# A change to a kernel

A Trainium2 kernel in Tile. Each change is traced through the code before it is run; then its result is given, and at the end why.

## The inputs

From the reference program:

~~~python
kernel_name = 'mk_conv_attn_hybrid_d2_conv_nchw96_e6d9df'
~~~

The reference program's inputs, by name, type and shape:

~~~text
x: float32 [8, 96, 64, 64]
L0_conv_norm_w: float32 [96]
L0_conv_norm_b: float32 [96]
L0_conv_in_proj_w: float32 [384, 96]
L0_conv_in_proj_b: float32 [384]
L0_conv_conv_w: float32 [192, 1, 3, 3]
L0_conv_conv_b: float32 [192]
L0_conv_x_proj_w: float32 [4, 38, 192]
L0_conv_dt_proj_w: float32 [4, 192, 6]
L0_conv_dt_proj_b: float32 [4, 192]
L0_conv_A_log: float32 [4, 192, 16]
L0_conv_Ds: float32 [4, 192]
L0_conv_out_norm_w: float32 [192]
L0_conv_out_norm_b: float32 [192]
L0_conv_out_proj_w: float32 [96, 192]
L0_conv_out_proj_b: float32 [96]
L1_attn_Wqkv: float32 [96, 288]
L1_attn_bqkv: float32 [288]
L1_attn_Wff: float32 [96, 96]
L1_attn_bff: float32 [96]
L1_ffn_W1: float32 [384, 96]
L1_ffn_b1: float32 [384]
L1_ffn_W2: float32 [96, 384]
L1_ffn_b2: float32 [96]
~~~

## The kernel

This version passes the check below.

~~~python
from contextlib import ExitStack
import numpy as np
import concourse.bass as bass
import concourse.tile as tile
from concourse import mybir
from concourse._compat import with_exitstack
from concourse.masks import make_identity
F32 = mybir.dt.float32
F16 = mybir.dt.float16
BF16 = mybir.dt.bfloat16
F8 = mybir.dt.float8e5
AF = mybir.ActivationFunctionType
ALU = mybir.AluOpType
PSUM = bass.MemoryType.PSUM
DRAM = bass.MemoryType.DRAM
DIM = 96
DI = 192
NS = 16
RK = 6
KD = 4
HH = 64
L = HH * HH
F = 512
NCH = L // F
ROWS = F // HH
HID = 384
TC = 128
NT = L // TC
NR = 4
NI = 12
SEG = TC + 1
W6 = 6 * SEG
HQ = TC // 4
LOGEXP = "natural_log_exp_and_others"
@with_exitstack
def vss_attn_ffn(ctx: ExitStack, tc: tile.TileContext, a: dict):
    nc = tc.nc
    x, out = a["x"], a["out"]
    npair = x.shape[0] // 2
    const = ctx.enter_context(tc.tile_pool(name="const", bufs=1))
    dram = ctx.enter_context(tc.tile_pool(name="scratch", bufs=2, space=DRAM))
    def load(name, shape, dtype=F32, part=None):
        t = const.tile(shape, dtype, name=f"c_{name}")
        nc.sync.dma_start(t if part is None else t[part], a[name])
        return t
    nc.scalar.preload_act_table_set(LOGEXP)
    ident = const.tile([128, 128], F32, name="ident")
    make_identity(nc, ident)
    eps5 = const.tile([128, 1], F32, name="eps5")
    nc.vector.memset(eps5, 1e-5)
    gmat = load("gmat", [DIM, DIM])
    c96 = load("c96", [DIM, DIM])
    j96 = load("j96", [DIM, DIM])
    hmask = load("hmask", [DIM, DIM])
    j192 = const.tile([DIM, DIM], F32, name="j192")
    nc.sync.dma_start(j192, a["j192"][0:DIM, 0, 0:DIM])
    c192 = const.tile([DIM, 2, DIM], F32, name="c192")
    nc.sync.dma_start(c192[:, 0], a["c192"][0:DIM, 0, 0:DIM])
    nc.vector.tensor_scalar(c192[:, 1], j192, -1.0, None, ALU.mult)
    nw = load("nw", [DIM, 1])
    nb = load("nb", [DIM, 1])
    winT = load("winT", [DIM, 2 * DI])
    inb = const.tile([128, 2], F32, name="inb")
    nc.sync.dma_start(inb, a["inb"][:, 0])
    convw = load("convw", [128, 2, 9])
    convb = load("convb", [128, 2])
    dtb = load("dtb", [128, KD, 2])
    xw = const.tile([128, KD, 3, 76], F32, name="xw")
    dtw = const.tile([128, KD, 3, 128], F32, name="dtw")
    for k in range(KD):
        nc.sync.dma_start(xw[:, k, :, 0:32], a["xw"][k, :, 0, :, 0:32])
        nc.sync.dma_start(xw[:, k, :, 32:64], a["xw"][k, :, 1, :, 0:32])
        nc.sync.dma_start(xw[:, k, :, 64:76], a["xw"][k, :, 0, :, 32:44])
        nc.sync.dma_start(dtw[64:76, k], a["dtw"][k])
    def cut(name, v, *rest):
        t = const.tile([DIM, 2, *rest], F32, name=f"c_{name}")
        nc.sync.dma_start(t[:, 0], v[0:DIM, 0])
        nc.sync.dma_start(t[0:32, 1], v[DIM:128, 0])
        nc.sync.dma_start(t[32:DIM, 1], v[0:64, 1])
        return t
    ds = cut("ds", a["ds"], KD)
    onw = cut("onw", a["onw"].unsqueeze(2), 1)
    onb = cut("onb", a["onb"].unsqueeze(2), 1)
    woT = cut("woT", a["woT"], DIM)
    inz = cut("inz", a["inb"][:, 1].unsqueeze(2), 1)
    outb = load("outb", [DIM, 1])
    wkv = load("wkv", [DIM + 1, 2 * DIM])
    wqT = load("wqT", [DIM, DIM + 1])
    wff = load("wff", [DIM, DIM])
    bff = load("bff", [DIM + 1, DIM], part=slice(DIM, DIM + 1))
    dsum = const.tile([DIM, 2], F32, name="dsum")
    nc.vector.tensor_reduce(dsum, ds, mybir.AxisListType.X, ALU.add)
    ad = dram.tile([KD, DI, NS], F32, name="ad", bufs=1)
    awd = dram.tile([KD, 128, 16, 128], F32, name="awd", bufs=1)
    with tc.tile_pool(name="aprep", bufs=1) as wp:
        am = wp.tile([128, KD, 2, NS], F32, name="am")
        nc.sync.dma_start(am, a["alog"])
        nc.scalar.activation(am, am, AF.Exp)
        nc.vector.tensor_scalar(am, am, -1.0, None, ALU.mult)
        for k in range(KD):
            nc.sync.dma_start(ad[k, 0:128], am[:, k, 0])
            nc.sync.dma_start(ad[k, 128:DI], am[0:64, k, 1])
        for k in range(KD):
            aw = wp.tile([128, 16, 128], F32, name="awp", bufs=4)
            nc.gpsimd.memset(aw, 0.0)
            for m in range(8):
                for r in range(NR):
                    c0 = 48 * (m % 4) + NI * r
                    t = aw[4 * m + r :: 32, r::4, NS * m : NS * m + NS]
                    v = ad[k, c0 : c0 + NI].rearrange("(q e) n -> q e n", e=3)
                    nc.sync.dma_start(t[:, 0:3], v)
                    nc.sync.dma_start(t[0::2, 3], v[1::2, 0])
            nc.sync.dma_start(awd[k], aw)
    w1q = const.tile([DIM, HID], F8, name="w1q")
    w2q = const.tile([128, 3, DIM], F8, name="w2q")
    b1q = const.tile([128, 3], F32, name="b1q")
    b2q = const.tile([DIM, 1], F32, name="b2q")
    with tc.tile_pool(name="wprep", bufs=1) as wp:
        w1 = wp.tile([DIM, HID], F32, name="w1")
        nc.sync.dma_start(w1, a["w1T"])
        nc.vector.tensor_copy(w1q, w1, saturate=False)
        w2 = wp.tile([128, 3, DIM], F32, name="w2")
        nc.sync.dma_start(w2, a["w2T"])
        nc.vector.tensor_copy(w2q, w2, saturate=False)
        b1 = wp.tile([128, 3], F32, name="b1")
        nc.sync.dma_start(b1, a["b1"])
        b18 = wp.tile([128, 3], F8, name="b18")
        nc.vector.tensor_copy(b18, b1, saturate=False)
        nc.vector.tensor_copy(b1q, b18)
        b2 = wp.tile([DIM, 1], F32, name="b2")
        nc.sync.dma_start(b2, a["b2"])
        b28 = wp.tile([DIM, 1], F8, name="b28")
        nc.vector.tensor_copy(b28, b2, saturate=False)
        nc.vector.tensor_copy(b2q, b28)
    def half(T):
        return 1 if T == 2 else 0
    def front(pair, xi, zs, ybuf):
        with ExitStack() as st:
            p1 = st.enter_context(tc.tile_pool(name="p1", bufs=1))
            tmp = st.enter_context(tc.tile_pool(name="p1t", bufs=2))
            ps = st.enter_context(tc.tile_pool(name="p1ps", bufs=4, space=PSUM))
            diag = p1.tile([128, 2, 9, 128], F32, name="diag")
            for j in range(2):
                for t in range(9):
                    nc.vector.tensor_scalar(
                        diag[:, j, t, :], ident, convw[:, j, t : t + 1], None, ALU.mult
                    )
            pad = [t.rearrange("p (h w) -> p h w", w=HH + 2) for t in ybuf]
            for t in ybuf:
                nc.gpsimd.memset(t, 0.0)
            xts = []
            for b in range(2):
                xt = p1.tile([DIM, L], F32, name="xt", bufs=2)
                xts.append(xt)
                nc.sync.dma_start(xt, x[2 * pair + b])
                bst = tmp.tile([DIM, NCH, 6], F32, name="bst")
                for c in range(NCH):
                    nc.vector.bn_stats(bst[:, c, :], xt[:, bass.ts(c, F)])
                mv = tmp.tile([DIM, 2], F32, name="mv")
                nc.vector.bn_aggr(mv, bst.rearrange("p c s -> p (c s)"))
                gps = ps.tile([128, F], F32, name="gps", tag="ps")
                nc.tensor.matmul(gps[:DIM, 0:1], gmat, mv[:, 0:1], start=True, stop=True)
                gm = tmp.tile([DIM, 1], F32, name="gm")
                nc.vector.tensor_copy(gm, gps[:DIM, 0:1])
                gd = tmp.tile([DIM, 1], F32, name="gd")
                nc.vector.tensor_tensor(gd, mv[:, 0:1], gm, ALU.subtract)
                gv = tmp.tile([DIM, 1], F32, name="gv")
                nc.vector.scalar_tensor_tensor(gv, gd, gd, mv[:, 1:2], ALU.mult, ALU.add)
                vps = ps.tile([128, F], F32, name="vps", tag="ps")
                nc.tensor.matmul(vps[:DIM, 0:1], gmat, gv, start=True, stop=True)
                gr = tmp.tile([DIM, 1], F32, name="gr")
                nc.scalar.activation(gr, vps[:DIM, 0:1], AF.Ln, bias=eps5[:DIM])
                nc.scalar.activation(gr, gr, AF.Exp, scale=-0.5)
                nc.vector.tensor_scalar(xt, xt, gm, gr, ALU.subtract, ALU.mult)
                for c in range(NCH):
                    cs = bass.ts(c, F)
                    cps = ps.tile([128, F], F32, name="cps", tag="ps")
                    nc.tensor.matmul(cps[:DIM], c96, xt[:, cs], start=True, stop=True)
                    sq = tmp.tile([DIM, F], F32, name="sq")
                    nc.scalar.activation(sq, cps[:DIM], AF.Square)
                    vp = ps.tile([128, F], F32, name="vp", tag="ps")
                    nc.tensor.matmul(vp[:DIM], j96, sq, start=True, stop=True)
                    rs = tmp.tile([DIM, F], F32, name="rs")
                    nc.scalar.activation(rs, vp[:DIM], AF.Ln, bias=eps5[:DIM])
                    nc.scalar.activation(rs, rs, AF.Exp, scale=-0.5)
                    nc.vector.tensor_tensor(xt[:, cs], cps[:DIM], rs, ALU.mult)
                    nc.vector.tensor_scalar(xt[:, cs], xt[:, cs], nw, nb, ALU.mult, ALU.add)
            for b in range(2):
                xt = xts[b]
                lo = slice(64 * b, 64 * b + 64)
                for c in range(NCH):
                    cs = bass.ts(c, F)
                    r0 = c * ROWS
                    pm = ps.tile([128, F], F32, name="pm", tag="ps")
                    nc.tensor.matmul(pm, winT[:, 0:128], xt[:, cs], start=True, stop=True)
                    pl = ps.tile([128, F], F32, name="pl", tag="ps")
                    nc.tensor.matmul(pl[lo], winT[:, 128:DI], xt[:, cs], start=True, stop=True)
                    nc.scalar.activation(
                        pad[b][:, r0 + 1 : r0 + 1 + ROWS, 1 : HH + 1],
                        pm.rearrange("p (h w) -> p h w", w=HH),
                        AF.Identity, bias=inb[:, 0:1],
                    )
                    nc.scalar.activation(
                        pad[2][lo, r0 + 1 : r0 + 1 + ROWS, 1 : HH + 1],
                        pl[lo].rearrange("p (h w) -> p h w", w=HH),
                        AF.Identity, bias=inb[lo, 1:2],
                    )
                    zt = tmp.tile([DIM, 2, F], F32, name="zt")
                    for g in range(2):
                        pz = ps.tile([128, F], F32, name="pz", tag="ps")
                        nc.tensor.matmul(
                            pz[:DIM], winT[:, DI + g * DIM : DI + (g + 1) * DIM], xt[:, cs],
                            start=True, stop=True,
                        )
                        nc.scalar.activation(
                            zt[:, g], pz[:DIM], AF.Silu, bias=inz[:, g]
                        )
                    nc.sync.dma_start(zs[b, :, :, cs].rearrange("g p l -> p g l"), zt)
            for T in range(3):
                for c in range(NCH):
                    r0 = c * ROWS
                    pc = ps.tile([128, F], F32, name="pc", tag="ps")
                    for t in range(9):
                        dy, dx = divmod(t, 3)
                        nc.tensor.matmul(
                            pc, diag[:, half(T), t, :],
                            pad[T][:, r0 + dy : r0 + dy + ROWS, dx : dx + HH],
                            start=(t == 0), stop=(t == 8),
                        )
                    nc.scalar.activation(
                        xi[T][:, bass.ts(c, F)], pc, AF.Silu, bias=convb[:, half(T) : half(T) + 1]
                    )
    def spread(dst, T, src):
        if T < 2:
            nc.sync.dma_start(dst(DI * T, 128), src)
        else:
            for b in range(2):
                nc.sync.dma_start(dst(DI * b + 128, 64), src[64 * b : 64 * b + 64])
    def prepare(xi, us, dl, du, bs, cs_):
        with ExitStack() as st:
            tmp = st.enter_context(tc.tile_pool(name="p2", bufs=3))
            ps = st.enter_context(tc.tile_pool(name="p2ps", bufs=3, space=PSUM))
            pd = st.enter_context(tc.tile_pool(name="p2pd", bufs=4, space=PSUM))
            for T in range(3):
                spread(lambda o, n: us[o : o + n], T, xi[T])
            dlv = dl.rearrange("k c s r i t -> k c (s r i) t")
            duv = du.rearrange("k c s r i t -> k c (s r i) t")
            for o in range(2):
                for c in range(NCH):
                    cs = bass.ts(c, F)
                    if o == 0:
                        u = [t[:, cs] for t in xi]
                    else:
                        u = []
                        for T in range(3):
                            ut = tmp.tile([128, F], F32, name=f"u{T}", bufs=2)
                            nc.gpsimd.tensor_copy(
                                ut.rearrange("p (w h) -> p w h", h=HH),
                                xi[T].rearrange("p (h w) -> p w h", w=HH)[:, bass.ts(c, ROWS), :],
                            )
                            u.append(ut)
                    for k in (o, o + 2):
                        pt = ps.tile([128, F], F32, name="pt")
                        for T in range(3):
                            nc.tensor.matmul(
                                pt[:76], xw[:, k, T], u[T], start=(T == 0), stop=(T == 2)
                            )
                        S = tmp.tile([128, F], F32, name="S")
                        nc.scalar.activation(S[:76], pt[:76], AF.Copy)
                        nc.sync.dma_start(bs[k, :, cs], S[0:32])
                        nc.sync.dma_start(cs_[k, :, cs], S[32:64])
                        for T in range(3):
                            pq = pd.tile([128, F], F32, name="pq")
                            nc.tensor.matmul(
                                pq, dtw[64:76, k, T], S[64:76], start=True, stop=True
                            )
                            d = tmp.tile([128, F], F32, name="delta")
                            nc.scalar.activation(
                                d, pq, AF.Softplus, bias=dtb[:, k, half(T) : half(T) + 1]
                            )
                            q = tmp.tile([128, F], F32, name="du")
                            nc.vector.tensor_tensor(q, d, u[T], ALU.mult)
                            j = slice(c * F // TC, (c + 1) * F // TC)
                            for v, t in ((dlv, d), (duv, q)):
                                spread(
                                    lambda o, n: v[k, j, o : o + n].rearrange("j p t -> p j t"),
                                    T, t.rearrange("p (j t) -> p j t", t=TC),
                                )
            nc.scalar.preload_act_table_set(LOGEXP)
    def scan(dl, du, bs, cs_, ys):
        with ExitStack() as st:
            st.enter_context(tc.manual_schedule())
            one = st.enter_context(tc.tile_pool(name="s1", bufs=1))
            wk = st.enter_context(tc.tile_pool(name="s2", bufs=2))
            ring = st.enter_context(tc.tile_pool(name="s4", bufs=4))
            pp = st.enter_context(tc.tile_pool(name="sps", bufs=1, space=PSUM))
            da = [pp.tile([128, 2 * F], F32, name=f"da{i}") for i in range(3)]
            yp = [pp.tile([128, F], F32, name=f"yp{i}") for i in range(2)]
            cw = [one.tile([128, 8, TC], F32, name=f"cw{i}") for i in range(3)]
            for t in da + yp:
                nc.vector.memset(t, 0.0)
            for t in cw:
                nc.vector.memset(t, 0.0)
            steps = []
            for k in range(KD):
                order = range(NT) if k < 2 else range(NT - 1, -1, -1)
                steps += [(k, c, i == 0) for i, c in enumerate(order)]
            N = len(steps)
            aw, dm, bt, dut, dbu, hs, yev = {}, {}, {}, {}, {}, {}, {}
            def load(s):
                if s >= N:
                    return
                k, c, first = steps[s]
                ts = bass.ts(c, TC)
                if first:
                    aw[k] = wk.tile([128, 16, 128], F32, name="aw")
                    nc.sync.dma_start(aw[k], awd[k])
                dm[s] = wk.tile([128, 4, TC], F32, name="dm")
                v = dl[k, c].rearrange("s r (q e) t -> q (s r) e t", q=4)
                nc.sync.dma_start(
                    dm[s][:, 0:3].rearrange("p e t -> p (e t)"),
                    v.rearrange("q p e t -> q p (e t)"),
                )
                for q in (0, 2):
                    nc.sync.dma_start(dm[s][32 * q : 32 * q + 32, 3], v[q + 1, :, 0])
                bt[s] = wk.tile([128, TC], F32, name="bt")
                for b in range(2):
                    nc.sync.dma_start(
                        bt[s][64 * b : 64 * b + 64],
                        bs[k, NS * b : NS * b + NS, ts].unsqueeze(0).to_broadcast([4, NS, TC]),
                    )
                for m in range(8):
                    b = m // 4
                    nc.sync.dma_start(
                        cw[s % 3][NS * m : NS * m + NS, m, :], cs_[k, NS * b : NS * b + NS, ts]
                    )
            def fetch(g):
                if g >= 4 * N:
                    return
                k, c, _ = steps[g // 4]
                dut[g] = ring.tile([128, NI, TC], F32, name="dut")
                nc.sync.dma_start(
                    dut[g],
                    du[k, c, :, g % 4].rearrange("s i t -> s (i t)").unsqueeze(1)
                    .to_broadcast([8, NS, NI * TC]),
                )
            def segs(t, back):
                o = 1 if back else 0
                return t[:, o : o + NI * SEG].rearrange("p (i u) -> p i u", u=SEG)
            def times(t):
                return t[:, 0 : NI * SEG].rearrange("p (i u) -> p i u", u=SEG)[:, :, 1:]
            def drive(g):
                if g >= 4 * N:
                    return
                s, r = divmod(g, 4)
                k, c, first = steps[s]
                back = k >= 2
                t = wk.tile([128, NI * SEG + 1], F32, name="dbu")
                start = segs(t, back)[:, :, TC if back else 0]
                if first:
                    nc.gpsimd.memset(start, 0.0)
                else:
                    nc.gpsimd.tensor_copy(
                        start, times(hs[s - 1][:, :, r])[:, :, 0 if back else TC - 1]
                    )
                nc.gpsimd.tensor_tensor(
                    times(t), dut.pop(g),
                    bt[s].unsqueeze(1).to_broadcast([128, NI, TC]), ALU.mult,
                )
                dbu[g] = t
            def decay(p):
                if p >= 8 * N:
                    return
                s, v = divmod(p, 8)
                r, hf = divmod(v, 2)
                k = steps[s][0]
                t = da[p % 3]
                cut = F - 3 * SEG - 1
                for e, u, x0, x1 in (
                    (0, 0, 0, TC), (4, 1, 0, TC), (1, 0, 0, TC), (5, 1, 0, TC), (2, 0, 0, TC),
                    (3, 1, cut, TC), (3, 0, 0, cut),
                ):
                    q, ii = 2 * hf + u, e - 3 * u
                    lo = e * SEG + 1
                    nc.tensor.matmul(
                        t[:, lo + x0 : lo + x1], aw[k][32 * q : 32 * q + 32, 4 * ii + r, :],
                        dm[s][32 * q : 32 * q + 32, ii, x0:x1], start=True, stop=True,
                    )
                e = t[:, 0:W6].rearrange("p (i u) -> p i u", u=SEG)[:, :, 1:]
                nc.scalar.activation(e, e, AF.Exp)
            def run(p):
                s, v = divmod(p, 8)
                r, hf = divmod(v, 2)
                if v == 0:
                    hs[s] = wk.tile([128, NI * SEG + 1, NR], F32, name="h")
                o = 1 if steps[s][0] >= 2 else 0
                d = slice(None, None, -1) if o else slice(None)
                w = slice(W6 * hf + o, W6 * hf + o + W6)
                nc.vector.tensor_tensor_scan(
                    hs[s][:, w, r][:, d], da[p % 3][:, o : o + W6][:, d],
                    dbu[4 * s + r][:, w][:, d], 0.0, ALU.mult, ALU.add,
                )
            def sums(s, f):
                if f == 0:
                    yev[s] = wk.tile([128, HQ, 48], F32, name="yev")
                h = hs[s][:, 1:, :].rearrange("p (i u) r -> p i u r", u=SEG)
                y = yp[f % 2]
                for j in range(8):
                    for q in range(4):
                        t = HQ * q + 8 * f + j
                        nc.tensor.matmul(
                            y[32 * q : 32 * q + 8, 48 * j : 48 * j + 48]
                            .rearrange("p (r i) -> p i r", r=NR),
                            cw[s % 3][:, :, t], h[:, :, t, :], start=True, stop=True,
                        )
                nc.scalar.activation(
                    yev[s][:, 8 * f : 8 * f + 8, :].rearrange("p j e -> p (j e)"),
                    y[:, 0 : 8 * 48], AF.Copy,
                )
            def store(s):
                k, c, _ = steps[s]
                for q in range(4):
                    t0 = c * TC + q * HQ
                    nc.sync.dma_start(ys[k, :, t0 : t0 + HQ, :], yev[s][32 * q : 32 * q + 8])
            load(0)
            load(1)
            for g in range(3):
                fetch(g)
            drive(0)
            decay(0)
            decay(1)
            for s in range(N + 1):
                for v in range(8):
                    p = 8 * s + v
                    if s < N:
                        if v % 2 == 0:
                            fetch(p // 2 + 3)
                            drive(p // 2 + 1)
                        decay(p + 2)
                        run(p)
                    if s > 0:
                        if v in (1, 2, 4, 5):
                            sums(s - 1, (1, 2, 4, 5).index(v))
                        if v == 6:
                            store(s - 1)
                    if v == 1 and 0 < s < N:
                        load(s + 1)
    def back(pair, ys, us, zs, t1):
        with ExitStack() as st:
            tmp = st.enter_context(tc.tile_pool(name="bk", bufs=2))
            psy = st.enter_context(tc.tile_pool(name="bky", bufs=2, space=PSUM))
            psc = st.enter_context(tc.tile_pool(name="bkc", bufs=2, space=PSUM))
            psv = st.enter_context(tc.tile_pool(name="bkv", bufs=2, space=PSUM))
            pso = st.enter_context(tc.tile_pool(name="bko", bufs=2, space=PSUM))
            for c in range(NCH):
                cs = bass.ts(c, F)
                for b in range(2):
                    zt = tmp.tile([DIM, 2, F], F32, name="z3")
                    nc.sync.dma_start(zt, zs[b, :, :, cs].rearrange("g p l -> p g l"))
                    ut = tmp.tile([DIM, 2, F], F32, name="ut")
                    nc.sync.dma_start(
                        ut,
                        us[DI * b : DI * b + DI, cs].rearrange("(g p) l -> p g l", p=DIM),
                    )
                    xr = tmp.tile([DIM, F], F32, name="xr")
                    nc.sync.dma_start(xr, x[2 * pair + b, :, cs])
                    yk = tmp.tile([128, KD, 4, DI], F32, name="yk")
                    for k in range(KD):
                        for e in range(4):
                            v = ys[k, 4 * b + e]
                            yd = yk[:, k, :, 48 * e : 48 * e + 48]
                            if k % 2 == 0:
                                nc.sync.dma_start(
                                    yd, v[cs].rearrange("(p j) e -> p j e", j=4)
                                )
                            else:
                                v = v.rearrange("(w g j) e -> w g j e", w=HH, j=4)
                                for g in range(2):
                                    nc.sync.dma_start(
                                        yd[64 * g : 64 * g + 64], v[:, 2 * c + g]
                                    )
                    yt = tmp.tile([DIM, 2, F], F32, name="yt")
                    for g in range(2):
                        py = psy.tile([128, F], F32, name="py")
                        for k in range(KD):
                            for j in range(4):
                                if k % 2 == 0:
                                    o = py[:DIM].rearrange("p (n j) -> p n j", j=4)[:, :, j]
                                else:
                                    o = py[:DIM].rearrange("p (g j w) -> p g j w", g=2, j=4)[
                                        :, :, j
                                    ]
                                nc.tensor.matmul(
                                    o, yk[:, k, j, g * DIM : (g + 1) * DIM], ident,
                                    start=(k + j == 0), stop=(k + j == KD + 2),
                                )
                        nc.vector.scalar_tensor_tensor(
                            yt[:, g], ut[:, g], dsum[:, g : g + 1], py[:DIM], ALU.mult, ALU.add
                        )
                    yc = []
                    sq = tmp.tile([DIM, 2, F], F32, name="sq")
                    for g in range(2):
                        p = psc.tile([128, F], F32, name="yc")
                        for i in range(2):
                            nc.tensor.matmul(
                                p[:DIM], c192[:, i ^ g], yt[:, i], start=(i == 0), stop=(i == 1)
                            )
                        nc.scalar.activation(sq[:, g], p[:DIM], AF.Square)
                        yc.append(p)
                    pv = psv.tile([128, F], F32, name="yv")
                    for g in range(2):
                        nc.tensor.matmul(
                            pv[:DIM], j192, sq[:, g], start=(g == 0), stop=(g == 1)
                        )
                    rs = tmp.tile([DIM, F], F32, name="yrs")
                    nc.scalar.activation(rs, pv[:DIM], AF.Ln, bias=eps5[:DIM])
                    nc.scalar.activation(rs, rs, AF.Exp, scale=-0.5)
                    po = pso.tile([128, F], F32, name="po")
                    for g in range(2):
                        gt = tmp.tile([DIM, F], F32, name=f"g{g}")
                        nc.vector.scalar_tensor_tensor(
                            gt, yc[g][:DIM], onw[:, g], rs, ALU.mult, ALU.mult
                        )
                        nc.vector.scalar_tensor_tensor(
                            gt, gt, onb[:, g], zt[:, g], ALU.add, ALU.mult
                        )
                        nc.tensor.matmul(
                            po[:DIM], woT[:, g], gt, start=(g == 0), stop=(g == 1)
                        )
                    nc.vector.scalar_tensor_tensor(
                        t1[b][:, cs], po[:DIM], outb, xr, ALU.add, ALU.add
                    )
    def tail(pair, t1):
        with ExitStack() as st:
            big = st.enter_context(tc.tile_pool(name="tb", bufs=1))
            tmp = st.enter_context(tc.tile_pool(name="tt", bufs=3))
            ps = st.enter_context(tc.tile_pool(name="tps", bufs=6, space=PSUM))
            psm = st.enter_context(tc.tile_pool(name="tpm", bufs=1, space=PSUM))
            def bank(name):
                return ps.tile([128, F], F32, name=name, tag="ps")
            def norm(src, dst, **kw):
                cp = bank("ncp")
                nc.tensor.matmul(cp[:DIM], c96, src, start=True, stop=True)
                sq = tmp.tile([DIM, F], F32, name="nsq")
                nc.scalar.activation(sq, cp[:DIM], AF.Square)
                vp = bank("nvp")
                nc.tensor.matmul(vp[:DIM], j96, sq, start=True, stop=True)
                rs = tmp.tile([DIM, F], F32, name="nrs")
                nc.scalar.activation(rs, vp[:DIM], AF.Ln, bias=eps5[:DIM])
                nc.scalar.activation(rs, rs, AF.Exp, scale=-0.5)
                nc.vector.tensor_tensor(dst, cp[:DIM], rs, ALU.mult, **kw)
            tn = [big.tile([DIM + 1, L], F32, name=f"tn{b}") for b in range(2)]
            for b in range(2):
                nc.gpsimd.memset(tn[b][DIM : DIM + 1], 1.0)
            pm = [psm.tile([128, F], F32, name=f"pm{b}", tag=f"pm{b}") for b in range(2)]
            nblk = L // 128
            for c in range(NCH):
                for b in range(2):
                    norm(t1[b][:, bass.ts(c, F)], tn[b][0:DIM, bass.ts(c, F)])
                for b in range(2):
                    for i in range(2 * c, 2 * c + 2):
                        pk = bank("pk")
                        for j in range(2):
                            nc.tensor.matmul(
                                pk[:, j * 2 * DIM : (j + 1) * 2 * DIM],
                                tn[b][:, bass.ts(2 * i + j, 128)], wkv, start=True, stop=True,
                            )
                        kv = tmp.tile([128, 2, 2, DIM], F32, name="kv")
                        nc.scalar.activation(
                            kv.rearrange("p j s e -> p (j s e)"), pk[:, : 4 * DIM], AF.Copy
                        )
                        for j in range(2):
                            nc.tensor.matmul(
                                pm[b][:DIM, :DIM], kv[:, j, 1], kv[:, j, 0],
                                start=(2 * i + j == 0), stop=(2 * i + j == nblk - 1),
                            )
            hm = []
            for b in range(2):
                mt = tmp.tile([DIM, DIM], F32, name="mt")
                nc.vector.tensor_tensor(mt, pm[b][:DIM, :DIM], hmask, ALU.mult)
                pg = bank("pg")
                nc.tensor.matmul(pg[:DIM, :DIM], mt, wff, start=True, stop=True)
                gs = tmp.tile([DIM, DIM], F32, name="gs")
                nc.vector.tensor_copy(gs, pg[:DIM, :DIM])
                ph = bank("ph")
                nc.tensor.matmul(ph[: DIM + 1, :DIM], wqT, gs, start=True, stop=True)
                hb = tmp.tile([DIM + 1, DIM], F32, name="hm")
                nc.vector.tensor_copy(hb, ph[: DIM + 1, :DIM])
                nc.vector.tensor_tensor(
                    hb[DIM : DIM + 1], hb[DIM : DIM + 1], bff[DIM : DIM + 1], ALU.add
                )
                hm.append(hb)
            def ffn(b, c):
                cs = bass.ts(c, F)
                pa = bank("pa")
                nc.tensor.matmul(pa[:DIM], hm[b], tn[b][:, cs], start=True, stop=True)
                t2 = tmp.tile([DIM, F], F32, name="t2")
                nc.vector.tensor_tensor(t2, t1[b][:, cs], pa[:DIM], ALU.add)
                tq = tmp.tile([DIM, F], F8, name="tq")
                norm(t2, tq, saturate=False)
                yield
                hq = tmp.tile([128, 3, F], F8, name="hq")
                for m in range(3):
                    p1 = bank("pf1")
                    nc.tensor.matmul(p1, w1q[:, bass.ts(m, 128)], tq, start=True, stop=True)
                    h16 = tmp.tile([128, F], F16, name="h16")
                    nc.scalar.activation(h16, p1, AF.Copy)
                    nc.vector.tensor_scalar(h16, h16, b1q[:, m : m + 1], 0.0, ALU.add, ALU.max)
                    nc.vector.tensor_copy(hq[:, m], h16, saturate=False)
                yield
                p2 = bank("pf2")
                for m in range(3):
                    nc.tensor.matmul(
                        p2[:DIM], w2q[:, m], hq[:, m], start=(m == 0), stop=(m == 2)
                    )
                y16 = tmp.tile([DIM, F], F16, name="y16")
                nc.scalar.activation(y16, p2[:DIM], AF.Copy)
                nc.vector.tensor_scalar(y16, y16, b2q, None, ALU.add)
                ot = tmp.tile([DIM, F], F32, name="ot")
                nc.gpsimd.tensor_tensor(ot, t2, y16, ALU.add)
                nc.sync.dma_start(out[2 * pair + b, :, cs], ot)
            going = []
            work = [(b, c) for c in range(NCH) for b in range(2)]
            for i in range(len(work) + 2):
                if i < len(work):
                    going.append(ffn(*work[i]))
                going = [g for g in going if next(g, 0) is None]
    for pair in range(npair):
        zs = dram.tile([2, 2, DIM, L], F32, name="zs")
        us = dram.tile([2 * DI, L], F32, name="us")
        dl = dram.tile([KD, NT, 8, NR, NI, TC], F32, name="dl")
        du = dram.tile([KD, NT, 8, NR, NI, TC], F32, name="du")
        bs = dram.tile([KD, 2 * NS, L], F32, name="bs")
        cs_ = dram.tile([KD, 2 * NS, L], F32, name="cs")
        ys = dram.tile([KD, 8, L, 48], F32, name="ys")
        with tc.tile_pool(name="xip", bufs=1) as xp:
            xi = [xp.tile([128, L], F32, name=f"xi{T}") for T in range(3)]
            with tc.tile_pool(name="yp", bufs=1) as yp:
                ybuf = [yp.tile([128, (HH + 2) ** 2], F32, name=f"y{T}") for T in range(3)]
                front(pair, xi, zs, ybuf)
            prepare(xi, us, dl, du, bs, cs_)
        scan(dl, du, bs, cs_, ys)
        with tc.tile_pool(name="t1p", bufs=1) as tp:
            t1 = [tp.tile([DIM, L], F32, name=f"t1_{b}") for b in range(2)]
            back(pair, ys, us, zs, t1)
            tail(pair, t1)
def _lay_out(i):
    import ml_dtypes
    f = np.float32
    def two(v):
        v = np.asarray(v, f)
        return np.ascontiguousarray(
            np.stack([v[:128], np.concatenate([v[128:], v[128:]])], axis=1)
        )
    d = {}
    x = np.asarray(i["x"], f)
    d["x"] = np.ascontiguousarray(x.reshape(x.shape[0], DIM, L))
    d["nw"] = np.asarray(i["L0_conv_norm_w"], f).reshape(DIM, 1)
    d["nb"] = np.asarray(i["L0_conv_norm_b"], f).reshape(DIM, 1)
    d["winT"] = np.ascontiguousarray(np.asarray(i["L0_conv_in_proj_w"], f).T)
    inb = np.asarray(i["L0_conv_in_proj_b"], f)
    d["inb"] = np.ascontiguousarray(np.stack([two(inb[:DI]), two(inb[DI:])], axis=1))
    d["convw"] = two(np.asarray(i["L0_conv_conv_w"], f).reshape(DI, 9))
    d["convb"] = two(i["L0_conv_conv_b"])
    xp = np.asarray(i["L0_conv_x_proj_w"], f)
    wd = xp[:, :RK].transpose(0, 2, 1)
    wb = xp[:, RK : RK + NS].transpose(0, 2, 1)
    wc = xp[:, RK + NS :].transpose(0, 2, 1)
    xw = np.zeros((KD, 128, 2, 3, 128), f)
    dtw = np.zeros((KD, 12, 3, 128), f)
    dpw = np.asarray(i["L0_conv_dt_proj_w"], f).transpose(0, 2, 1)
    places = [(0, 0, slice(0, 128), slice(0, 128)), (1, 1, slice(0, 128), slice(0, 128)),
              (2, 0, slice(0, 64), slice(128, 192)), (2, 1, slice(64, 128), slice(128, 192))]
    for T, b, rows, ch in places:
        for base in (0, 64, 96):
            o = base + NS * b
            xw[:, rows, 0, T, o : o + NS] = wb[:, ch]
            xw[:, rows, 1, T, o : o + NS] = wc[:, ch]
        o = 32 + RK * b
        xw[:, rows, 0, T, o : o + RK] = wd[:, ch]
        dtw[:, RK * b : RK * (b + 1), T, rows] = dpw[:, :, ch]
    d["xw"], d["dtw"] = xw, dtw
    d["dtb"] = np.ascontiguousarray(
        two(np.asarray(i["L0_conv_dt_proj_b"], f).T).transpose(0, 2, 1)
    )
    d["ds"] = two(np.asarray(i["L0_conv_Ds"], f).T)
    d["alog"] = np.ascontiguousarray(
        two(np.asarray(i["L0_conv_A_log"], f).transpose(1, 0, 2)).transpose(0, 2, 1, 3)
    )
    d["onw"] = two(i["L0_conv_out_norm_w"])
    d["onb"] = two(i["L0_conv_out_norm_b"])
    d["woT"] = two(np.asarray(i["L0_conv_out_proj_w"], f).T)
    d["outb"] = np.asarray(i["L0_conv_out_proj_b"], f).reshape(DIM, 1)
    wqkv = np.asarray(i["L1_attn_Wqkv"], f)
    bqkv = np.asarray(i["L1_attn_bqkv"], f)
    waug = np.concatenate([wqkv, bqkv[None]], axis=0)
    d["wkv"] = np.ascontiguousarray(waug[:, DIM:])
    d["wqT"] = np.ascontiguousarray(waug[:, :DIM].T)
    d["wff"] = np.asarray(i["L1_attn_Wff"], f)
    d["bff"] = np.asarray(i["L1_attn_bff"], f).reshape(1, DIM)
    d["w1T"] = np.ascontiguousarray(np.asarray(i["L1_ffn_W1"], f).T)
    d["b1"] = np.ascontiguousarray(np.asarray(i["L1_ffn_b1"], f).reshape(3, 128).T)
    d["w2T"] = np.ascontiguousarray(
        np.asarray(i["L1_ffn_W2"], f).T.reshape(3, 128, DIM).transpose(1, 0, 2)
    )
    d["b2"] = np.asarray(i["L1_ffn_b2"], f).reshape(DIM, 1)
    e = np.arange(DIM)
    d["gmat"] = ((e[:, None] // 3 == e[None] // 3) / 3.0).astype(f)
    d["j96"] = np.full((DIM, DIM), 1.0 / DIM, f)
    d["c96"] = (np.eye(DIM) - 1.0 / DIM).astype(f)
    d["hmask"] = ((e[:, None] // 16 == e[None] // 16) * 16.0**-0.5).astype(f)
    p = np.arange(128)
    one = np.ones((128, 128))
    h0, h1 = (p < 64) * 1.0, (p >= 64) * 1.0
    j192 = np.stack(
        [one, h0[:, None] * one, h1[:, None] * one, one * h0[None], one * h1[None],
         np.outer(h0, h0) + np.outer(h1, h1)], axis=1) / DI
    eye = np.eye(128)
    same = np.stack([eye, 0 * eye, 0 * eye, 0 * eye, 0 * eye, eye], axis=1)
    d["j192"] = np.ascontiguousarray(j192.astype(f))
    d["c192"] = np.ascontiguousarray((same - j192).astype(f))
    sel = np.zeros((128, 3, NS, 128), f)
    for n in range(NS):
        for base in (0, 64, 96):
            sel[base + n, 0, n, :] = 1.0
            sel[base + NS + n, 1, n, :] = 1.0
            sel[base + n, 2, n, :64] = 1.0
            sel[base + NS + n, 2, n, 64:] = 1.0
    d["sel"] = sel.astype(ml_dtypes.bfloat16)
    return d
def kernel(**inputs):
    import concourse.bacc as _bacc
    import concourse.tile as _tile
    from concourse import mybir as _mybir
    from concourse.bass_utils import run_bass_kernel_spmd as _run
    arrays = {f"in_{n}_dram": v for n, v in _lay_out(inputs).items()}
    shape = tuple(inputs["x"].shape)
    nc = _bacc.Bacc("TRN2", target_bir_lowering=False, num_devices=1)
    aps = {}
    for n, v in arrays.items():
        t = nc.dram_tensor(n, v.shape, _mybir.dt.from_np(v.dtype), kind="ExternalInput")
        aps[n[3:-5]] = t.ap()
    o = nc.dram_tensor("out_0_dram", (shape[0], DIM, L), F32, kind="ExternalOutput")
    aps["out"] = o.ap()
    with _tile.TileContext(nc) as tc:
        vss_attn_ffn(tc, aps)
    r = _run(nc, [arrays], core_ids=[0])
    return r.results[0]["out_0_dram"].reshape(shape)
~~~

## The check

Each version is built for the chip and then run in the instruction-level simulator with its race detector on. The run must end, and the outputs must be finite and agree with the reference within bounds. A version can fail by a data race, a semaphore race, a deadlock, NaN or inf, wrong values, a read of memory that it has not written, or a refusal by the build. The simulator fills memory that was never written with NaN and refuses most reads of bytes that still belong to an earlier tile. Tile gives a tile its slot at its first write; tiles of one tag take their slots in the order in which the code first writes them, while other ready work may be reordered; a deadlock over slots is found when the kernel is built. The race detector takes semaphore waits and drains, with what follows from them, as order. Queue order serves between TensorE's matmuls and transposes, except in the row-tile case below; on another engine it does not order a compute instruction's write after an earlier compute instruction's read, whatever the distance. It also counts as data races, when nothing orders them, two engines on one PSUM bank and 32-partition quadrant, reads included; two matmuls from different row tiles of one tiling mode into one bank and quadrant; and two Pool instructions in which different Q7 cores both read or both write the same 16 partitions, the cores being counted from each operand's start partition. A wait on an engine's compute instruction covers its earlier compute instructions. Most reads of SBUF or PSUM bytes last written under another tensor's name are refused, padding included.

## Change 1, to the kernel above

~~~diff
--- before.py
+++ after.py
@@ -26,6 +26,7 @@
 HID = 384
 TC = 128
 NT = L // TC
+NB = 4
 NR = 4
 NI = 12
 SEG = TC + 1
@@ -241,9 +242,12 @@
             tmp = st.enter_context(tc.tile_pool(name="p2", bufs=3))
             ps = st.enter_context(tc.tile_pool(name="p2ps", bufs=3, space=PSUM))
             pd = st.enter_context(tc.tile_pool(name="p2pd", bufs=4, space=PSUM))
+            zero = tmp.tile([1, TC], F32, name="zero", bufs=1)
+            nc.vector.memset(zero, 0.0)
+            nc.sync.dma_start(dl[KD * NT, 0, 0, 0:1], zero)
             for T in range(3):
                 spread(lambda o, n: us[o : o + n], T, xi[T])
-            dlv = dl.rearrange("k c s r i t -> k c (s r i) t")
+            dlv = dl[: KD * NT].rearrange("(k c) s r i t -> k c (s r i) t", k=KD)
             duv = du.rearrange("k c s r i t -> k c (s r i) t")
             for o in range(2):
                 for c in range(NCH):
@@ -296,7 +300,7 @@
             pp = st.enter_context(tc.tile_pool(name="sps", bufs=1, space=PSUM))
             da = [pp.tile([128, 2 * F], F32, name=f"da{i}") for i in range(3)]
             yp = [pp.tile([128, F], F32, name=f"yp{i}") for i in range(2)]
-            cw = [one.tile([128, 8, TC], F32, name=f"cw{i}") for i in range(3)]
+            cw = [one.tile([128, 8, NB * TC], F32, name=f"cw{i}") for i in range(2)]
             for t in da + yp:
                 nc.vector.memset(t, 0.0)
             for t in cw:
@@ -311,28 +315,33 @@
                 if s >= N:
                     return
                 k, c, first = steps[s]
-                ts = bass.ts(c, TC)
                 if first:
                     aw[k] = wk.tile([128, 16, 128], F32, name="aw")
                     nc.sync.dma_start(aw[k], awd[k])
                 dm[s] = wk.tile([128, 4, TC], F32, name="dm")
-                v = dl[k, c].rearrange("s r (q e) t -> q (s r) e t", q=4)
+                v = dl[k * NT + c]
                 nc.sync.dma_start(
-                    dm[s][:, 0:3].rearrange("p e t -> p (e t)"),
-                    v.rearrange("q p e t -> q p (e t)"),
+                    dm[s].rearrange("p e t -> p (e t)"),
+                    bass.AP(v.tensor, v.offset, [[3 * TC, 4], [NI * TC, 32], [1, 4 * TC]]),
                 )
-                for q in (0, 2):
-                    nc.sync.dma_start(dm[s][32 * q : 32 * q + 32, 3], v[q + 1, :, 0])
-                bt[s] = wk.tile([128, TC], F32, name="bt")
+            def load_bc(s):
+                if s >= N:
+                    return
+                k, c, _ = steps[s]
+                c0 = c // NB * NB * TC
+                ts = slice(c0, c0 + NB * TC)
+                i = s // NB
+                bt[i] = wk.tile([128, NB * TC], F32, name="bt")
                 for b in range(2):
                     nc.sync.dma_start(
-                        bt[s][64 * b : 64 * b + 64],
-                        bs[k, NS * b : NS * b + NS, ts].unsqueeze(0).to_broadcast([4, NS, TC]),
+                        bt[i][64 * b : 64 * b + 64],
+                        bs[k, NS * b : NS * b + NS, ts].unsqueeze(0)
+                        .to_broadcast([4, NS, NB * TC]),
                     )
                 for m in range(8):
                     b = m // 4
                     nc.sync.dma_start(
-                        cw[s % 3][NS * m : NS * m + NS, m, :], cs_[k, NS * b : NS * b + NS, ts]
+                        cw[i % 2][NS * m : NS * m + NS, m, :], cs_[k, NS * b : NS * b + NS, ts]
                     )
             def fetch(g):
                 if g >= 4 * N:
@@ -365,7 +374,8 @@
                     )
                 nc.gpsimd.tensor_tensor(
                     times(t), dut.pop(g),
-                    bt[s].unsqueeze(1).to_broadcast([128, NI, TC]), ALU.mult,
+                    bt[s // NB][:, bass.ts(c % NB, TC)].unsqueeze(1)
+                    .to_broadcast([128, NI, TC]), ALU.mult,
                 )
                 dbu[g] = t
             def decay(p):
@@ -402,27 +412,36 @@
                 )
             def sums(s, f):
                 if f == 0:
-                    yev[s] = wk.tile([128, HQ, 48], F32, name="yev")
+                    yev[s] = (
+                        yev.pop(s - 1) if s % 2
+                        else wk.tile([128, 2, HQ, 48], F32, name="yev")
+                    )
                 h = hs[s][:, 1:, :].rearrange("p (i u) r -> p i u r", u=SEG)
                 y = yp[f % 2]
                 for j in range(8):
                     for q in range(4):
                         t = HQ * q + 8 * f + j
+                        tb = steps[s][1] % NB * TC + t
                         nc.tensor.matmul(
                             y[32 * q : 32 * q + 8, 48 * j : 48 * j + 48]
                             .rearrange("p (r i) -> p i r", r=NR),
-                            cw[s % 3][:, :, t], h[:, :, t, :], start=True, stop=True,
+                            cw[s // NB % 2][:, :, tb], h[:, :, t, :], start=True, stop=True,
                         )
                 nc.scalar.activation(
-                    yev[s][:, 8 * f : 8 * f + 8, :].rearrange("p j e -> p (j e)"),
+                    yev[s][:, steps[s][1] % 2, 8 * f : 8 * f + 8, :].rearrange("p j e -> p (j e)"),
                     y[:, 0 : 8 * 48], AF.Copy,
                 )
             def store(s):
                 k, c, _ = steps[s]
+                c = min(c, steps[s - 1][1])
                 for q in range(4):
-                    t0 = c * TC + q * HQ
-                    nc.sync.dma_start(ys[k, :, t0 : t0 + HQ, :], yev[s][32 * q : 32 * q + 8])
+                    nc.sync.dma_start(
+                        ys[k, :, c * TC : (c + 2) * TC, :]
+                        .rearrange("m (c q j) e -> q m c (j e)", c=2, q=4)[q],
+                        yev[s][32 * q : 32 * q + 8].rearrange("p c j e -> p c (j e)"),
+                    )
             load(0)
+            load_bc(0)
             load(1)
             for g in range(3):
                 fetch(g)
@@ -441,10 +460,12 @@
                     if s > 0:
                         if v in (1, 2, 4, 5):
                             sums(s - 1, (1, 2, 4, 5).index(v))
-                        if v == 6:
+                        if v == 6 and s % 2 == 0:
                             store(s - 1)
                     if v == 1 and 0 < s < N:
                         load(s + 1)
+                    if v == 3 and s % NB == 1:
+                        load_bc(s + NB - 1)
     def back(pair, ys, us, zs, t1):
         with ExitStack() as st:
             tmp = st.enter_context(tc.tile_pool(name="bk", bufs=2))
@@ -628,7 +649,7 @@
     for pair in range(npair):
         zs = dram.tile([2, 2, DIM, L], F32, name="zs")
         us = dram.tile([2 * DI, L], F32, name="us")
-        dl = dram.tile([KD, NT, 8, NR, NI, TC], F32, name="dl")
+        dl = dram.tile([KD * NT + 1, 8, NR, NI, TC], F32, name="dl")
         du = dram.tile([KD, NT, 8, NR, NI, TC], F32, name="du")
         bs = dram.tile([KD, 2 * NS, L], F32, name="bs")
         cs_ = dram.tile([KD, 2 * NS, L], F32, name="cs")
~~~

### Trace

1. The diff, hunk by hunk.
   - `NB = 4` is new.
   - `prepare` adds a `zero` tile `[1, TC]`, a VectorE memset and a DMA into `dl[KD * NT, 0, 0, 0:1]`; `dlv` is now built from the first 128 rows of `dl`.
   - `cw` goes from three `[128, 8, 128]` tiles to two `[128, 8, 512]` tiles.
   - `load` fills `dm` with one DMA through a hand-built `bass.AP`. The bt/cw loads move to `load_bc`, one per four steps.
   - `drive` takes a slice of `bt[s // NB]`.
   - `sums` indexes `cw[s // NB % 2]` at `tb`, and `yev` becomes `[128, 2, HQ, 48]`, shared by two steps.
   - `store` writes two chunks per DMA. The main loop stores on even `s` and calls `load_bc(s + NB - 1)` at v == 3 when `s % NB == 1`.
   - `dl` becomes `[KD*NT + 1, 8, 4, 12, 128]`.

2. Layout of `dl`. A row is 8·4·12·128 = 49152 elements. Row k·32+c is the old `[k, c]`, and `"(k c) s r i t -> k c (s r i) t"` gives 384 channels as before. `spread` writes 0..127, 128..191, 192..319 and 320..383, so rows 0..127 are complete.

3. Does the hand-built read map correctly? `[[3 * TC, 4], [NI * TC, 32], [1, 4 * TC]]` sends partition 32q+p to element 1536p + 384q, for 512 elements. The old load put channels 3q..3q+2 of row p in slots 0..2, which matches. Slot 3 now holds channel 3q+3; for q = 0 and 2 the old code put `v[q + 1, :, 0]` there, channels 3 and 9, the same values. For q = 1 and 3 slot 3 is extra. `decay` reads ii = e − 3u: at u = 0, ii runs 0..3 with q even; at u = 1, e is 4, 5 or 3, so ii runs 0..2. Odd-q slot 3 is never read.

4. Does that read leave its bounds or meet unwritten bytes? The furthest element is 31·1536 + 1152 + 512 = 49280, which is 128 past the row. For rows 0..126 that is the first channel of the next row, written in `prepare`. For row 127 it is elements 0..127 of row 128, exactly what the `zero` DMA fills. `dl[KD * NT, 0, 0, 0:1]` is `[1, 128]`, like `zero`. The rest of the pad row is not read. The write is repeated for each pair, inside the pair's own `dl` tile.

5. Is this read ordered after its writers? The pattern carries `v.tensor` and `v.offset`, so it names the same tensor as the spread writes and the zero DMA, and Tile derives dependencies from access patterns. It is a DRAM pattern, so the SBUF rule about later dims stepping partitions does not apply: the SBUF side is `dm[s].rearrange("p e t -> p (e t)")`, plain 128 × 512. Matching `[4, 32, 512]` against `[128, 512]` is the same pairing as the old 384-wide load. An overlapping source is harmless; the Trainium skill's DMA page says a source may repeat and only a destination may not.

6. Group contents of `load_bc`. Forward, steps 0..3 have c = 0..3 and c0 = 0. Backward, steps 64..67 have c = 31..28, and `c // NB * NB * TC` gives 28·128 for the first. `c % NB` then gives 3, 2, 1, 0. NT = 32 divides by 4, so no group spans two k.

7. Timing of `bt`. `load_bc(0)` precedes `drive(0)`. At s = 1, v = 3 comes `load_bc(4)`, writing bt[1]; its first reader is `drive(16)`, at p = 30 (s = 3, v = 6). At s = 5, bt[2] needs the slot of bt[0], last read by `drive(15)` at p = 28 (s = 3, v = 4). At s = 125, `load_bc(128)` returns. Two slots suffice and every first write follows the earlier last read in program order.

8. Timing of `cw`. At s = 5, `load_bc(8)` writes cw[0]. Steps 0..3 use cw[0]; the last is `sums(3, 3)`, issued at s = 4, v = 5, before the load. Group 2 is first used by `sums(8, 0)` at s = 9. At s = 1 cw[1] is fresh, and step 0 reads cw[0]. Off-diagonal blocks stay zero from the memset, since each DMA covers only `[NS * m : NS * m + NS, m, :]`. Cross-engine WAR is left to Tile's semaphores, and those waits point to earlier work.

9. `sums` operands. `tb = c % 4 * 128 + t` peaks at 511. `cw[...][:, :, tb]` is `[128, 8]`, element step 512, within a 16-bit step. PSUM outputs and banks are untouched, so row-tile and collision behaviour does not alter.

10. `yev`. Step 0 allocates; step 1 does `yev.pop(0)` and keeps the tile as yev[1]. `store(1)` runs at s = 2, v = 6, after `sums(1, 3)` at v = 5. At s = 128 `store(127)` finds yev[127]. Both halves are written: c%2 is 0 and 1 forward, 1 and 0 backward. `min` gives 0 for steps 0, 1 and 30 for steps 64, 65, always even, so half c%2 goes to the matching destination chunk. Slot reuse: step 4's tile at s = 5 needs `store(1)` from s = 2, already queued on sync and depending only on past ACT work. No cycle.

11. `store` shapes. The destination after `[q]` is `[8, 2, 1536]`; (j e) merges because j steps 48. The source is `[8, 2, 1536]`. The chunk order c, q, j matches t = 32q + 8f + j.

12. Space in `scan`: cw 32768, aw 16384, dm 4096, bt 4096, dbu about 12.4 KB, h 49568, yev 24576, dut 24576; about 168.5 KB, plus some 18.5 KB of constants. That is near 187 KB against about 213 KB. The `zero` tile adds one 512-byte row in `prepare`, where growth is small.

13. Weighing. No step leaves a fault. The riskiest new access is the overrunning `dm` read; `nc.sync.dma_start(dl[KD * NT, 0, 0, 0:1], zero)` closes its last row, and `decay`'s index list ignores the extra slot. What remains is the builder's acceptance of the positional `bass.AP` on a DRAM tile. The forecast is a pass.

Verdict before the run: it passes the check (chance of passing: 85 in 100).

### Result

The version passed the check. It also gave the right result on a Trainium2 chip.

## Why change 1 passed

A near version produced NaN or inf:

~~~text
NonfiniteError: dl_457 has 128 nan elements, 0.1953125%
~~~

From that version to this one:

~~~diff
--- before.py
+++ after.py
@@ -243,4 +243,7 @@
             ps = st.enter_context(tc.tile_pool(name="p2ps", bufs=3, space=PSUM))
             pd = st.enter_context(tc.tile_pool(name="p2pd", bufs=4, space=PSUM))
+            zero = tmp.tile([1, TC], F32, name="zero", bufs=1)
+            nc.vector.memset(zero, 0.0)
+            nc.sync.dma_start(dl[KD * NT, 0, 0, 0:1], zero)
             for T in range(3):
                 spread(lambda o, n: us[o : o + n], T, xi[T])
~~~

The place most likely to break is the single `dm` load. Its pattern `[[3 * TC, 4], [NI * TC, 32], [1, 4 * TC]]` takes 512 elements from each start. The furthest start is 31·1536 + 1152 = 48768, so the read ends at 49280, 128 past a row of 49152 elements.

For rows 0 to 126 the excess is the next row's first channel, which `prepare` writes. For row 127 it is the start of the added row 128, and only `nc.sync.dma_start(dl[KD * NT, 0, 0, 0:1], zero)` writes that.

The near version lacks `zero`, its memset and this DMA. Its message reports 128 nan elements at 0.1953125%, which gives 65536 elements: exactly one 128 × 512 load, with the 128-element overrun unwritten. Row 127 (k = 3, c = 31) is likely the one, since the message names no step.

The rule comes from the checker: memory never written holds NaN, and a float32 DMA load that reads it, like this one, stops the run. The code never uses the value, because `decay` reads slot 3 only for even q and the overrun lies in q = 3.

The trace in hindsight. The forecast was right. Step 4 decided it: it recounted the furthest element as 49280, found the 128 elements past the row, and named the `zero` DMA as the writer for row 127. Step 3 added that odd-q slot 3 is never consumed. The near version's 128 NaN among 65536 elements confirms the count in step 4. The pass settles the doubt in step 13 about the builder accepting the hand-built `bass.AP` on a DRAM tile. It also shows that the order claimed in step 5 held in the simulator. Step 5 rested partly on how Tile tracks such a pattern, which the printed lines do not show.

To carry over. When several loads are merged into one hand-built pattern with wider rows, compute its furthest element for the last row and find who writes the bytes past the end, even if no later instruction uses them.
